# A change to a kernel

A Trainium2 kernel in raw Bass. Each change is traced through the code before it is run; then its result is given, and at the end why.

## The inputs

The reference program's inputs, by name, type and shape:

~~~text
x: float32 [50000, 128]
src: int32 [25000]
dst: int32 [25000]
edge_attr_64: float32 [25000, 64]
L0_gnn_W: float32 [128, 128]
L0_gnn_b: float32 [128]
L1_gnn_w1: float32 [320, 128]
L1_gnn_b1: float32 [128]
L1_gnn_w2: float32 [128, 128]
L1_gnn_b2: float32 [128]
L1_gnn_wg: float32 [320, 128]
L1_gnn_bg: float32 [128]
L1_gnn_wu: float32 [256, 128]
L1_gnn_bu: float32 [128]
~~~

## The kernel

This version passes the check below. Parts that the changes do not touch are left out, as marked.

~~~python
import numpy as np
import concourse.bass as bass
from concourse import mybir
from contextlib import ExitStack
F32, I32, F16, BF16 = mybir.dt.float32, mybir.dt.int32, mybir.dt.float16, mybir.dt.bfloat16
ALU, ACT = mybir.AluOpType, mybir.ActivationFunctionType
def gnn_kernel(nc, x, src, dst, edge_attr, W, b, w1, b1, w2, b2, wg, bg, wu, bu, out):
    P = 128
    N, D = x.shape
    E = src.shape[0]
    DE = edge_attr.shape[1]
    K = P - 2
    GT = 4
    T_REAL = -(-E // K)
    T = -(-T_REAL // (2 * GT)) * 2 * GT
    G = T // GT
    STEPS = G // 2
    R = 5
    RSTEPS = G // R
    assert RSTEPS * R == G
    SLOTS = T * P
    LAST_ROWS = E - (T_REAL - 1) * K
    NODE_GROUP = GT * P
    NG = -(-N // NODE_GROUP)
    NG_LAST_P = (N - (NG - 1) * NODE_GROUP) // GT
    PAIRS = NG // 2
    assert NG % 2 == 0 and 2 * STEPS == PAIRS + 1 and (N - (NG - 1) * NODE_GROUP) % GT == 0
    HI = -(-N // P)
    HC = -(-HI // P)
    NO_KEY = 65535.0
    SKIP = 70000.0
    FAR = 1.0e6
    EPS = 1e-5
    C1_TILES = T_REAL - P
    def dram(name, shape, dt):
        return nc.dram_tensor(name, shape, dt, kind="Internal").ap()
    key_rows = dram("key_rows", (T, P), F32)
    node_tab = dram("node_tab", (HI * P, 2), F32)
    src_feat = dram("src_feat", (SLOTS, D), F32)
    messages = dram("messages", (SLOTS, D), F32)
    x1_tab = dram("x1_tab", (SLOTS + N, D), F32)
    def slots_of(tab, g):
        return tab[bass.ds(g * (GT * P), GT * P), :].rearrange("(t s) d -> s t d", s=P)
    def nodes_of(tab, g, base=0, parts=P):
        return tab[bass.ds(g * NODE_GROUP + base, parts * GT), :].rearrange("(p j) d -> p (j d)", j=GT)
    ctx = ExitStack()
    with ctx:
        def sb(name, shape, dt=F32):
            return ctx.enter_context(nc.sbuf_tensor(name, shape, dt))
        def sem(name):
            return ctx.enter_context(nc.semaphore(name))
        bank = [ctx.enter_context(nc.psum_tensor(f"bank{i}", [P, 512], F32)) for i in range(8)]
        ident = sb("ident", [P, P])
        before = sb("before", [P, P])
# ... lines 55 to 76 left out
        QK, QS, QD, QB, QF, QL = range(6)
# ... lines 78 to 88 left out
        firstlast = sb("firstlast", [P, T, 2])
        valid, tmp_c = sb("valid", [P, T]), sb("tmp_c", [P, T])
        idx_src, idx_dst = sb("idx_src", [P, T], I32), sb("idx_dst", [P, T], I32)
        idx_out, idx_x1 = sb("idx_out", [P, T], I32), sb("idx_x1", [P, T], I32)
        rdst, weight0, weight1 = sb("rdst", [P, T]), sb("weight0", [P, T]), sb("weight1", [P, T])
# ... lines 94 to 97 left out
        tab = tab_flat[:, :].rearrange("p (a h) -> p a h", a=9)
        tab_i = sb("tab_i", [P, HI], I32)
        tab_out = sb("tab_out", [P, HC, P, 2])
        part = sb("part", [P, 2, T])
# ... lines 102 to 112 left out
        room = sb("room", [P, 38 * GT * D])
        taken = [0, 0]
        def view(area, slots, *shape):
            lo = taken[area]
            taken[area] += slots
            assert taken[area] <= 38
            v_ = room[:, lo * GT * D:(lo + slots) * GT * D]
            if shape[0] == "rows":
                return v_.rearrange("p (u e) -> p u e", u=slots)
            if shape[0] == "tiles":
                return v_.rearrange("p (t d) -> p t d", d=D)
            return v_.rearrange("p (u t d) -> p u t d", u=slots, t=GT)
        xs, axs = view(0, 2, "groups"), view(0, 2, "groups")
        tabs = sb("tabs", [P, 2, GT, 2])
        ids_h, ids_a, ids_c = (sb(f"ids_{n}", [P, 2, GT], I32) for n in "hac")
        ids_b, ids_d = (sb(f"ids_{n}", [P, R, GT], I32) for n in "bd")
        flw = sb("flw", [P, 2, GT, 2])
        PT = 2 * GT
        nx, nz, nx1, nh, nz2, nout = ([view(0, 2, "tiles") for _ in range(2)] for _ in range(6))
        nx1T = [view(0, 2, "rows") for _ in range(2)]
        class Norm:
            def __init__(self, name, n):
                self.st = sb(name + "_st", [P, n, 6])
                self.tmp = sb(name + "_tmp", [P, 4, n])
                self.mean, self.var, self.mhalf, self.rstd = (sb(name + t, [P, n]) for t in ("_mean", "_var", "_mhalf", "_rstd"))
        shift_n = sb("shift_n", [P, 2 * PT])
        norm_n, norm_e = Norm("norm_n", 2 * PT), Norm("norm_e", R * GT)
        sN = {n: sem("n_" + n) for n in ("z1", "norm", "x1", "T", "Tev", "O", "h", "z2", "out")}
        sN_x, sN_x1st, sN_outst = ([sem(f"n_{n}_{q}") for q in range(2)] for n in ("x", "x1st", "outst"))
        sH_xs, sH_st = ([sem(f"h_{n}{u}") for u in range(2)] for n in ("xs", "st"))
        s_hids = sem("h_ids")
        sA = {n: sem("a_" + n) for n in ("ids", "flw", "part", "partev")}
        sA_xs, sA_tab = ([sem(f"a_{n}{u}") for u in range(2)] for n in ("xs", "tab"))
        s_carry0, s_carry1, s_cst0, s_cst1, s_cpe0, s_cpe1 = (sem(n) for n in ("s_carry0", "s_carry1", "s_cst0", "s_cst1", "s_cpe0", "s_cpe1"))
        AT = (0, 1, 0, 1, 2)
        bx1, bz, bh = view(1, R, "groups"), view(1, R, "groups"), view(1, R, "groups")
        baT = view(1, 3, "rows")
        bS, bxs = view(1, R, "groups"), view(1, R, "groups")
        bkey, bxd = view(1, R, "rows"), view(1, R, "groups")
        sB = {n: sem("b_" + n) for n in ("ids", "S", "A", "Aev", "O", "h", "z", "x1")}
        sB_xs, sB_key, sB_xd, sB_st = ([sem(f"b_{n}{u}") for u in range(R)] for n in ("xs", "key", "xd", "st"))
# ... lines 154 to 161 left out
        sC_xs, sC_xd, sC_ea, sC_st = ([sem(f"c_{n}{u}") for u in range(2)] for n in ("xs", "xd", "ea", "st"))
# ... lines 163 to 166 left out
        block = ctx.enter_context(nc.Block())
        def steps(eng, body, count=STEPS):
            body(0)
            with eng.Fori(1, count - 1) as s:
                body(s)
            body(count - 1)
        assert STEPS % 2 == 1 and PAIRS == 2 * STEPS - 1
        HALF = STEPS // 2
        def steps_h(eng, body):
            body(0, 0, 0)
            body(1, 0, 1)
            body(2, 1, 0)
            with eng.Fori(1, HALF) as i:
                body(i * 2 + 1, i, 1)
                body(i * 2 + 2, i + 1, 0)
        def steps_a(eng, body):
            body(0, HALF, 1)
            body(1, HALF + 1, 0)
            body(2, HALF + 1, 1)
            with eng.Fori(1, HALF - 1) as i:
                body(i * 2 + 1, i + HALF + 1, 0)
                body(i * 2 + 2, i + HALF + 1, 1)
            body(STEPS - 2, 2 * HALF, 0)
            body(STEPS - 1, 2 * HALF, 1)
        def first(s):
            return isinstance(s, int) and s == 0
        def before_pair(k, n):
            return isinstance(k, int) and k < n
        def free(eng, semaphore, g, back):
            if not (isinstance(g, int) and g < back):
                eng.wait_ge(semaphore, g - back + 1)
        def back3(u):
            return next(d for d in range(1, R + 1) if AT[(u - d) % R] == AT[u])
        class Chain:
            def __init__(self, eng, semaphore, share=0):
                self.eng, self.semaphore, self.share, self.base, self.used = eng, semaphore, share, 0, 0
            def begin(self, s):
                self.base, self.used = s * self.share, 0
            def link(self, ins, beside=None, n=0):
                self.used += 1
                ins.then_inc(self.semaphore, 1)
                if beside is not None:
                    beside(n)
                self.eng.wait_ge(self.semaphore, self.base + self.used)
            def end(self):
                assert self.used <= self.share, self.used
                if self.used < self.share:
                    self.eng.sem_inc(self.semaphore, self.share - self.used)
        def inv_sqrt(chain, y, v_, mhalf, tmp, beside=None, n=0):
            nc.vector.tensor_scalar(mhalf, v_, -0.5, None, ALU.mult)
            chain.link(nc.vector.tensor_scalar(y.bitcast(I32), v_.bitcast(I32), -0.5, float(0x5F3759DF), ALU.mult, ALU.add), beside, n)
            for i in range(3):
                chain.link(nc.vector.tensor_tensor(tmp, y, y, ALU.mult), beside, n + 3 * i + 1)
                chain.link(nc.vector.tensor_tensor(tmp, tmp, mhalf, ALU.mult), beside, n + 3 * i + 2)
                chain.link(nc.vector.scalar_tensor_tensor(y, tmp, 1.5, y, ALU.add, ALU.mult), beside, n + 3 * i + 3)
        @block.vector
        def _(v):
# ... lines 224 to 321 left out
            def sums(nm, lo, hi, beside=lambda i: None):
                tmp, st = nm.tmp, nm.st
                nc.vector.tensor_tensor(tmp[:, 0, lo:hi], st[:, lo:hi, 1], st[:, lo:hi, 4], ALU.add)
                nc.vector.tensor_tensor(tmp[:, 1, lo:hi], st[:, lo:hi, 1], st[:, lo:hi, 4], ALU.subtract)
                chain.link(nc.vector.tensor_tensor(tmp[:, 2, lo:hi], st[:, lo:hi, 2], st[:, lo:hi, 5], ALU.add), beside, 0)
                nc.vector.tensor_scalar(nm.mean[:, lo:hi], tmp[:, 0, lo:hi], 0.5, None, ALU.mult)
                chain.link(nc.vector.scalar_tensor_tensor(tmp[:, 3, lo:hi], tmp[:, 1, lo:hi], D / 4.0, tmp[:, 1, lo:hi], ALU.mult, ALU.mult), beside, 1)
                chain.link(nc.vector.tensor_tensor(tmp[:, 3, lo:hi], tmp[:, 3, lo:hi], tmp[:, 2, lo:hi], ALU.add), beside, 2)
                chain.link(nc.vector.tensor_scalar(nm.var[:, lo:hi], tmp[:, 3, lo:hi], 1.0 / D, EPS, ALU.mult, ALU.add), beside, 3)
                inv_sqrt(chain, nm.rstd[:, lo:hi], nm.var[:, lo:hi], nm.mhalf[:, lo:hi], tmp[:, 0, lo:hi], beside, 4)
            def stats(nm, at, z, n):
                for t in range(n):
                    ins = nc.vector.bn_stats(nm.st[:, at + t, :], z[:, t, :])
                return ins
            def normalize(nm, at, dest, z, n):
                for t in range(n):
                    ins = nc.vector.tensor_scalar(dest[:, t, :], z[:, t, :], nm.mean[:, at + t:at + t + 1],
                                                  nm.rstd[:, at + t:at + t + 1], ALU.subtract, ALU.mult)
                return ins
            def nodes(j, q, here=True, beside=lambda i: None):
                k = j * 2 + q
                there = not before_pair(k, 2)
                if here:
                    v.wait_ge(sN_x[q], 32 * (j + 1))
                    if there:
                        v.wait_ge(sN["x1"], k - 1)
                    nc.vector.tensor_tensor(nz[q], nx[q], plain_h[:, :].unsqueeze(1).to_broadcast([P, PT, D]),
                                            ALU.add).then_inc(sN["z1"], 1)
                if there:
                    v.wait_ge(sN["h"], 2 * (k - 1))
                    if not before_pair(k, 4):
                        v.wait_ge(sN["out"], k - 3)
                    nc.vector.tensor_tensor(nz2[q], nx1[q], nh[q], ALU.add).then_inc(sN["z2"], 1)
                if here:
                    v.wait_ge(sN["z1"], k + 1)
                    last = stats(norm_n, 0, nz[q], PT)
                if there:
                    v.wait_ge(sN["z2"], k - 1)
                    last = stats(norm_n, PT, nz2[q], PT)
                chain.link(last)
                lo, hi = 0 if here else PT, 2 * PT if there else PT
                if not before_pair(k, 1):
                    v.wait_ge(sN["x1"], k if here else PAIRS)
                if not before_pair(k, 3):
                    v.wait_ge(sN["out"], k - 2)
                sums(norm_n, lo, hi, beside)
                nc.vector.scalar_tensor_tensor(shift_n[:, lo:hi], norm_n.mean[:, lo:hi], -1.0, norm_n.rstd[:, lo:hi],
                                               ALU.mult, ALU.mult).then_inc(sN["norm"], 1)
            def hot(s, u, t):
                g = s * 2 + u
                if t == 0 and not first(s):
                    v.wait_ge(s_hot_used, g - 1)
                at = g * GT + t
                nc.vector.tensor_scalar(hot_lo[:, u, t, :], iota_h[:, 0:P], lo_f[:, bass.ds(at, 1)], None, ALU.is_equal)
                ins = nc.vector.tensor_scalar(hot_hi[:, u, t, :], iota_h[:, :], hi_f[:, bass.ds(at, 1)], None, ALU.is_equal)
                if t == GT - 1:
                    ins.then_inc(s_hot, 1)
            chain = Chain(v, sem("s_chain_h"), share=16)
            def step_h(s, j, q):
                def beside(i):
                    if 1 <= i <= 2 * GT:
                        hot(s, (i - 1) // GT, (i - 1) % GT)
                chain.begin(s)
                nodes(j, q, True, beside)
                chain.end()
# ... lines 387 to 413 left out
            chain = Chain(v, sem("s_chain_a"), share=18)
            def step_a(s, j, q):
                chain.begin(s)
                nodes(j, q, not (isinstance(s, int) and s == STEPS - 1))
                for u in range(2):
                    g = s * 2 + u
                    v.wait_ge(sA_tab[u], 64 * (s + 1))
                    if not first(s):
                        v.wait_ge(sA["part"], g - 1)
                    nc.vector.tensor_copy(idx_x1[:, bass.ds(g * GT, GT)], tabs[:, u, :, 1])
                    chain.link(nc.vector.tensor_tensor(weight0[0:K, bass.ds(g * GT, GT)], tabs[0:K, u, :, 0],
                                                       rdst[0:K, bass.ds(g * GT, GT)], ALU.mult))
                    nc.vector.tensor_tensor(flw[:, u, :, :], firstlast[:, bass.ds(g * GT, GT), :],
                                            weight0[:, bass.ds(g * GT, GT)].unsqueeze(2).to_broadcast([P, GT, 2]),
                                            ALU.mult).then_inc(sA["flw"], 1)
                chain.end()
            steps_a(v, step_a)
            chain.begin(STEPS)
            nodes(STEPS, 0, False)
# ... lines 433 to 446 left out
            def select(S, keys, weights, s, u, s_key, s_used, s_out):
                g = s * R + u
                v.wait_ge(s_key[u], 16 * (s + 1))
                free(v, s_used, g, R)
                for t in range(GT):
                    at = g * GT + t
                    ins = nc.vector.tensor_scalar(S[:, u, t, :], keys[:, u, t * P:(t + 1) * P], cols[:, QK, bass.ds(at, 1)],
                                                  weights[:, bass.ds(at, 1)], ALU.is_equal, ALU.mult)
                ins.then_inc(s_out, 1)
            def edge_layer(keys, S, weights, xd, h, z, dest, sem_of, s_key, s_xd, xd_count, s_st, st_count, s_done):
                def residual(s, u):
                    g = s * R + u
                    v.wait_ge(s_xd[u], xd_count * (s + 1))
                    v.wait_ge(sem_of["h"], g + 1)
                    free(v, s_done, g, R)
                    nc.vector.tensor_tensor(z[:, u, :, :], xd[:, u, :, :], h[:, u, :, :], ALU.add).then_inc(sem_of["z"], 1)
                def statistics(s, u):
                    v.wait_ge(sem_of["z"], s * R + u + 1)
                    return stats(norm_e, u * GT, z[:, u, :, :], GT)
# ... lines 466 to 490 left out
            def product_c(g, u, n):
                v.wait_ge(sC["M"], g + 1)
                v.wait_ge(sC["g"], g + 1)
                if n is not None:
                    v.wait_ge(sC_st[u], 16 * n)
                nc.vector.scalar_tensor_tensor(cm[:, u, :, :].rearrange("p t d -> p (t d)"), cg[:, u, :, :].rearrange("p t d -> p (t d)"),
                                               1.0, bank[5][:, :], ALU.add, ALU.mult).then_inc(sC["m"], 1)
            def step_c(s):
                for u in range(2):
                    g = s * 2 + u
                    if not first(s):
                        v.wait_ge(sC["part"], g - 1)
                    nc.vector.tensor_tensor(cfl[:, u, :, :], firstlast[:, bass.ds(g * GT, GT), :],
                                            weight1[:, bass.ds(g * GT, GT)].unsqueeze(2).to_broadcast([P, GT, 2]),
# ... lines 505 to 522 left out
        def _(act):
            def turn():
                act.sem_inc(s_act_turn, 1)
            act.wait_ge(s_load, 16 * 15)
            nc.scalar.activation(plain_h[:, :], bias_in[:, B_B, :], ACT.Tanh).then_inc(s_act0, 1)
            def keep_part(g, u, s_part, s_partev, b0):
                act.wait_ge(s_part, g + 1)
                turn()
                nc.scalar.activation(part[:, :, bass.ds(g * GT, GT)].rearrange("p a t -> p t a"),
                                     bank[b0 + u][:, 0:2 * GT].rearrange("p (t a) -> p t a", a=2), ACT.Copy).then_inc(s_partev, 1)
            def nodes(j, q, here=True):
                k = j * 2 + q
                act.wait_ge(sN["norm"], k + 1)
                if here:
                    if not before_pair(k, 2):
                        act.wait_ge(sN_x1st[q], 32 * j)
                    turn()
                    for t in range(PT):
                        ins = nc.scalar.activation(nx1[q][:, t, :], nz[q][:, t, :], ACT.Identity, bias=shift_n[:, t:t + 1],
                                                   scale=norm_n.rstd[:, t:t + 1])
                    ins.then_inc(sN["x1"], 1)
                if not before_pair(k, 2):
                    if not before_pair(k, 4):
                        act.wait_ge(sN_outst[q], 32 * (j - 1))
                    turn()
                    for t in range(PT):
                        ins = nc.scalar.activation(nout[q][:, t, :], nz2[q][:, t, :], ACT.Identity,
                                                   bias=shift_n[:, PT + t:PT + t + 1], scale=norm_n.rstd[:, PT + t:PT + t + 1])
                    ins.then_inc(sN["out"], 1)
                if here:
                    for w in range(2):
                        act.wait_ge(sN["T"], 2 * k + w + 1)
                        if not before_pair(k, 2):
                            act.wait_ge(sN["O"], 2 * k + w - 3)
                        nc.scalar.activation(nx1T[q][:, w, :], bank[w][:, :], ACT.Copy).then_inc(sN["Tev"], 1)
                    if not before_pair(k, 2):
                        act.wait_ge(sN["z2"], k - 1)
                    for w in range(2):
                        act.wait_ge(sN["O"], 2 * k + w + 1)
                        nc.scalar.activation(nh[q][:, w * GT:(w + 1) * GT, :].rearrange("p t d -> p (t d)"), bank[2 + w][:, :],
                                             ACT.Silu).then_inc(sN["h"], 1)
            steps_h(act, lambda s, j, q: nodes(j, q))
            def step_a(s, j, q):
                for u in range(2):
                    if not first(s):
                        keep_part(s * 2 - 2 + u, u, sA["part"], sA["partev"], 4)
                nodes(j, q, not (isinstance(s, int) and s == STEPS - 1))
# ... lines 570 to 573 left out
            def tanh_b(g, u):
                act.wait_ge(sB["O"], g + 1)
                free(act, sB["z"], g, R)
                nc.scalar.activation(bh[:, u, :, :].rearrange("p t d -> p (t d)"), bank[3 + AT[u]][:, :], ACT.Tanh).then_inc(sB["h"], 1)
            def step_b(s):
                for u in range(R):
                    g = s * R + u
                    act.wait_ge(sB["A"], g + 1)
                    free(act, sB["O"], g, back3(u))
                    nc.scalar.activation(baT[:, AT[u], :], bank[AT[u]][:, :], ACT.Copy).then_inc(sB["Aev"], 1)
                    if not (first(s) and u == 0):
                        tanh_b(g - 1, (u - 1) % R)
# ... lines 586 to 590 left out
            def gates_c(g, u):
                early = isinstance(g, int) and g < 2
                act.wait_ge(sC["H"], g + 1)
                if not early:
                    act.wait_ge(sC["M"], g - 1)
                nc.scalar.activation(chT[:, u, :], bank[3][:, :], ACT.Silu, bias=b1c[:, 0:1]).then_inc(sC["h"], 1)
                act.wait_ge(sC["G"], g + 1)
                if not early:
                    act.wait_ge(sC["m"], g - 1)
                nc.scalar.activation(cg[:, u, :, :].rearrange("p t d -> p (t d)"), bank[4][:, :], ACT.Tanh, scale=0.5).then_inc(sC["g"], 1)
            def step_c(s):
                for u in range(2):
                    g = s * 2 + u
                    act.wait_ge(sC["T"], g + 1)
                    if not first(s):
                        act.wait_ge(sC["G"], g - 1)
                    nc.scalar.activation(csT[:, u, :], bank[0][:, :], ACT.Copy).then_inc(sC["sT"], 1)
                    nc.scalar.activation(ceT[:, u, :], bank[2][0:DE, :], ACT.Copy).then_inc(sC["eT"], 1)
                    if not (first(s) and u == 0):
                        gates_c(g - 1, 1 - u)
                    if not first(s):
                        keep_part(g - 2, u, sC["part"], sC["partev"], 6)
# ... lines 613 to 619 left out
            def silu_d(g, u):
                act.wait_ge(sD["O"], g + 1)
                free(act, sD["z"], g, R)
                nc.scalar.activation(dh[:, u, :, :].rearrange("p t d -> p (t d)"), bank[6 + u % 2][:, :], ACT.Silu).then_inc(sD["h"], 1)
            def step_d(s):
                for u in range(R):
                    g = s * R + u
                    free(act, sD["O"], g, back3(u))
                    act.wait_ge(sD["T"], g + 1)
                    nc.scalar.activation(dxT[:, AT[u], :], bank[3 + AT[u]][:, :], ACT.Copy).then_inc(sD["Tev"], 1)
                    act.wait_ge(sD["A"], g + 1)
                    nc.scalar.activation(daT[:, AT[u], :], bank[AT[u]][:, :], ACT.Copy).then_inc(sD["Aev"], 1)
                    if not (first(s) and u == 0):
                        silu_d(g - 1, (u - 1) % R)
# ... lines 634 to 639 left out
        def _(pe):
            mm = nc.tensor.matmul
            def transpose(dest, src_, parts=P):
                return nc.tensor.transpose(dest, src_, ident[0:parts, 0:parts])
# ... lines 644 to 653 left out
            for a in range(2):
                for c in range(2):
                    transpose(bank[2][:, 2 * a + c:2 * a + c + 1], line_ex[0:1, a, c * P:(c + 1) * P], 1)
            mm(bank[3][:, :], ones[0:1, 0:P], line[0:1, 2:4, :].rearrange("o a b -> o (a b)"), start=True, stop=True).then_inc(s_pe0, 1)
            pe.wait_ge(s_chain, mark["rows"])
            for n in range(6):
# ... lines 660 to 664 left out
            def bias_mm(dest, n):
                return mm(dest, onesb[:, :], bias3[:, n, :].unsqueeze(1).to_broadcast([P, GT, D]), start=True, stop=False)
            def tile_at(t):
                return slice(t * P, (t + 1) * P)
            def nodes(j, q):
                k = j * 2 + q
                pe.wait_ge(sN["x1"], k + 1)
                for w in range(2):
                    if not before_pair(k, 1):
                        pe.wait_ge(sN["Tev"], 2 * k + w - 1)
                    for t in range(GT):
                        ins = transpose(bank[w][:, tile_at(t)], nx1[q][:, w * GT + t, :])
                    ins.then_inc(sN["T"], 1)
                for w in range(2):
                    pe.wait_ge(sN["Tev"], 2 * k + w + 1)
                    if not before_pair(k, 1):
                        pe.wait_ge(sN["h"], 2 * k + w - 1)
                    bias_mm(bank[2 + w][:, :], B_BU)
                    for t in range(GT):
                        ins = mm(bank[2 + w][:, tile_at(t)], nx1T[q][:, w, tile_at(t)], wux[:, :], start=False, stop=t == GT - 1)
                    ins.then_inc(sN["O"], 1)
            def step_h(s, j, q):
                nodes(j, q)
                for u in range(2):
                    pe.wait_ge(s_hot, s * 2 + u + 1)
                    for t in range(GT):
                        ins = mm(bank[7][:, 0:HI], hot_lo[0:K, u, t, :], hot_hi[0:K, u, t, :], start=False, stop=False)
                    ins.then_inc(s_hot_used, 1)
            steps_h(pe, step_h)
            mm(bank[7][:, 0:HI], zerosb[:, 0:P], zerosb[:, 0:HI], start=False, stop=True).then_inc(s_pe0, 1)
            pe.wait_ge(s_chain, mark["counts"])
            mm(bank[5][:, 0:HI], before[:, :], tab[:, 0, :], start=True, stop=True)
            mm(bank[6][:, 0:HI], ones[:, 0:P], tab[:, 0, :], start=True, stop=True).then_inc(s_pe0, 1)
            pe.wait_ge(s_chain, mark["tab"])
            for c in range(HC):
                n = min(P, HI - c * P)
                for w, q in enumerate((5, 6)):
                    ins = transpose(bank[4 + w][0:n, c * P:(c + 1) * P], tab[:, q, c * P:c * P + n])
            ins.then_inc(s_pe0, 1)
            pe.wait_ge(s_chain, mark["tabout"])
            def step_a(s, j, q):
                if not (isinstance(s, int) and s == STEPS - 1):
                    nodes(j, q)
                for u in range(2):
                    g = s * 2 + u
                    pe.wait_ge(sA_xs[u], 16 * (s + 1))
                    pe.wait_ge(sA["flw"], g + 1)
                    if not first(s):
                        pe.wait_ge(sA["partev"], g - 1)
                    for t in range(GT):
                        ins = mm(bank[4 + u][:, 2 * t:2 * t + 2], axs[:, u, t, :], flw[:, u, t, :], start=t == 0, stop=t == GT - 1)
                    ins.then_inc(sA["part"], 1)
            steps_a(pe, step_a)
            def carry_mm(s_cpe):
                pe.wait_ge(s_cpe, 1)
                for a in range(2):
                    for c in range(2):
                        ins = transpose(bank[6][:, (2 * a + c) * P:(2 * a + c + 1) * P], carry[:, a, c * P:(c + 1) * P])
                ins.then_inc(s_cpe, 1)
            carry_mm(s_cpe0)
            def out_b(g, u):
                pe.wait_ge(sB["Aev"], g + 1)
                free(pe, sB["h"], g, back3(u))
                o = bank[3 + AT[u]]
                bias_mm(o[:, :], B_B)
                for t in range(GT):
                    ins = mm(o[:, tile_at(t)], baT[:, AT[u], tile_at(t)], WT[:, :], start=False, stop=t == GT - 1)
                ins.then_inc(sB["O"], 1)
            def step_b(s):
                for u in range(R):
                    g = s * R + u
                    pe.wait_ge(sB_xs[u], 16 * (s + 1))
                    pe.wait_ge(sB["S"], g + 1)
                    free(pe, sB["Aev"], g, back3(u))
                    for t in range(GT):
                        ins = mm(bank[AT[u]][:, tile_at(t)], bxs[:, u, t, :], bS[:, u, t, :], start=t == 0, stop=t == GT - 1)
                    ins.then_inc(sB["A"], 1)
                    if not (first(s) and u == 0):
                        out_b(g - 1, (u - 1) % R)
# ... lines 744 to 750 left out
            def transposes_c(s, u):
                g = s * 2 + u
                pe.wait_ge(sC_xd[u], 16 * (s + 1))
                short = isinstance(g, int) and g == G - 1
                pe.wait_ge(sC_ea[u], 16 * (s + 1) + (16 if short else 0))
                pe.wait_ge(sC_xs[u], 64 * (s + 1))
                if not (first(s) and u == 0):
# ... lines 758 to 766 left out
            def messages_c(g, u):
# ... lines 768 to 773 left out
                mm(bank[3][:, :], w1d[:, :], cdT[:, u, :], start=False, stop=False)
                mm(bank[3][:, :], w1e[:, :], ceT[:, u, :], start=False, stop=True).then_inc(sC["H"], 1)
                if later:
                    pe.wait_ge(sC["g"], g)
# ... lines 778 to 790 left out
            def part_c(g, u):
                pe.wait_ge(sC["m"], g + 1)
                pe.wait_ge(sC["cfl"], g + 1)
                if not (isinstance(g, int) and g < 2):
                    pe.wait_ge(sC["partev"], g - 1)
                for t in range(GT):
                    ins = mm(bank[6 + u][:, 2 * t:2 * t + 2], cm[:, u, t, :], cfl[:, u, t, :], start=t == 0, stop=t == GT - 1)
                ins.then_inc(sC["part"], 1)
            def step_c(s):
                for u in range(2):
                    g = s * 2 + u
                    transposes_c(s, u)
                    if not first(s):
                        part_c(g - 2, u)
                    if not (first(s) and u == 0):
                        messages_c(g - 1, 1 - u)
# ... lines 807 to 816 left out
            def out_d(g, u):
                pe.wait_ge(sD["Tev"], g + 1)
                pe.wait_ge(sD["Aev"], g + 1)
                free(pe, sD["h"], g, 2 if u else 1)
                o = bank[6 + u % 2]
                bias_mm(o[:, :], B_BU)
                for t in range(GT):
                    mm(o[:, tile_at(t)], dxT[:, AT[u], tile_at(t)], wux[:, :], start=False, stop=False)
                    ins = mm(o[:, tile_at(t)], daT[:, AT[u], tile_at(t)], wua[:, :], start=False, stop=t == GT - 1)
                ins.then_inc(sD["O"], 1)
# ... lines 827 to 848 left out
        def _(sp):
# ... lines 850 to 871 left out
            def load_nodes(j, q):
                for w in range(2):
                    g = (j * 2 + q) * 2 + w
                    parts = NG_LAST_P if isinstance(g, int) and g == NG - 1 else P
                    sp.dma_start(nx[q][0:parts, w * GT:(w + 1) * GT, :].rearrange("p j d -> p (j d)"),
                                 nodes_of(x, g, 0, parts)).then_inc(sN_x[q], 16)
            def store_nodes(j, q, tile, table, base, s_done):
                for w in range(2):
                    g = (j * 2 + q) * 2 + w
                    parts = NG_LAST_P if isinstance(g, int) and g == NG - 1 else P
                    sp.dma_start(nodes_of(table, g, base, parts),
                                 tile[0:parts, w * GT:(w + 1) * GT, :].rearrange("p j d -> p (j d)")).then_inc(s_done, 16)
            def nodes(j, q, here=True, ahead=True):
                k = j * 2 + q
                if ahead:
                    sp.wait_ge(sN["z1"], k + 1)
                    load_nodes(j + 1, q)
                if here:
                    sp.wait_ge(sN["x1"], k + 1)
                    store_nodes(j, q, nx1[q], x1_tab, SLOTS, sN_x1st[q])
                if not before_pair(k, 2):
                    sp.wait_ge(sN["out"], k - 1)
                    store_nodes(j - 1, q, nout[q], out, 0, sN_outst[q])
            load_nodes(0, 0)
            load_nodes(0, 1)
            def step_h(s, j, q):
                for u in range(2):
                    sp.wait_ge(sH_xs[u], 64 * (s + 1))
                    sp.dma_start(slots_of(src_feat, s * 2 + u), xs[:, u, :, :]).then_inc(sH_st[u], 16)
                nodes(j, q)
            steps_h(sp, step_h)
            sp.wait_ge(s_chain, mark["tabout"])
            full = HC - 1
            sp.dma_start(node_tab[0:full * P * P, :].rearrange("(c p l) w -> p c (l w)", p=P, l=P),
                         tab_out[:, 0:full, :, :].rearrange("p c l w -> p c (l w)")).then_inc(s_tab, 16)
            sp.dma_start(node_tab[full * P * P:HI * P, :].rearrange("(p l) w -> p (l w)", l=P),
                         tab_out[0:HI - full * P, full, :, :].rearrange("p l w -> p (l w)")).then_inc(s_tab, 16)
            for u in range(2):
                sp.wait_ge(sH_st[u], 16 * STEPS)
            def load_a(s, u):
                if not first(s):
                    sp.wait_ge(sA["part"], s * 2 + u - 1)
                sp.dma_start(axs[:, u, :, :], slots_of(src_feat, s * 2 + u)).then_inc(sA_xs[u], 16)
            def step_a(s, j, q):
                end = isinstance(s, int)
                if not (end and s == STEPS - 1):
                    for u in range(2):
                        load_a(s + 1, u)
                nodes(j, q, not (end and s == STEPS - 1), not (end and s >= STEPS - 3))
            for u in range(2):
                load_a(0, u)
            body = step_a
            body(0, HALF, 1)
            body(1, HALF + 1, 0)
            body(2, HALF + 1, 1)
            with sp.Fori(1, HALF - 2) as i:
                body(i * 2 + 1, i + HALF + 1, 0)
# ... lines 929 to 939 left out
            def load_b(s, u):
                g = s * R + u
                free(sp, sB["S"], g, R)
                sp.dma_start(bkey[:, u, :], key_rows[bass.ds(g * GT, GT), :].rearrange("t s -> (t s)").unsqueeze(0)
                             .to_broadcast([P, GT * P])).then_inc(sB_key[u], 16)
                free(sp, sB["A"], g, R)
                sp.dma_start(bxs[:, u, :, :], slots_of(src_feat, g)).then_inc(sB_xs[u], 16)
            def store_b(s, u):
                g = s * R + u
                sp.wait_ge(sB["x1"], g + 1)
                sp.dma_start(slots_of(x1_tab, g), bx1[:, u, :, :]).then_inc(sB_st[u], 16)
            def step_b(s):
                if not (isinstance(s, int) and s == RSTEPS - 1):
                    for u in range(R):
                        load_b(s + 1, u)
                if not first(s):
                    for u in range(R):
                        store_b(s - 1, u)
# ... lines 958 to 964 left out
            def load_c(s, u):
                g = s * 2 + u
                if not first(s):
                    sp.wait_ge(sC["T"], g - 1)
                sp.dma_start(cxd[:, u, :, :], slots_of(x1_tab, g)).then_inc(sC_xd[u], 16)
                at = g * (GT * K)
                if isinstance(g, int) and g == G - 1:
# ... lines 972 to 975 left out
                else:
                    sp.dma_start(cea[0:K, u, :, :],
                                 edge_attr[bass.ds(at, GT * K), :].rearrange("(t i) d -> i t d", i=K)).then_inc(sC_ea[u], 16)
            def store_c(g, u):
                sp.wait_ge(sC["m"], g + 1)
                sp.dma_start(slots_of(messages, g), cm[:, u, :, :]).then_inc(sC_st[u], 16)
            def step_c(s):
                for u in range(2):
                    if not (isinstance(s, int) and s == STEPS - 1):
                        load_c(s + 1, u)
                    if not (first(s) and u == 0):
                        store_c(s * 2 + u - 1, 1 - u)
# ... lines 988 to 1003 left out
            def load_d(s, u):
                g = s * R + u
                free(sp, sD["S"], g, R)
                sp.dma_start(dkey[:, u, :], key_rows[bass.ds(g * GT, GT), :].rearrange("t s -> (t s)").unsqueeze(0)
                             .to_broadcast([P, GT * P])).then_inc(sD_key[u], 16)
                free(sp, sD["A"], g, R)
                sp.dma_start(dms[:, u, :, :], slots_of(messages, g)).then_inc(sD_ms[u], 16)
            def load_residual_d(s, u):
                g = s * R + u
                free(sp, sD["z"], g, R)
                sp.dma_start(dxd[:, u, :, :], slots_of(x1_tab, g)).then_inc(sD_xd[u], 16)
            for u in range(R):
                load_d(0, u)
                load_residual_d(0, u)
            def step_d(s):
                for u in range(R):
                    load_d(s + 1, u)
                for u in range(R):
                    load_residual_d(s + 1, u)
# ... lines 1023 to 1028 left out
        def _(pool):
            nc.gpsimd.iota(iota_i[:, :], pattern=[[1, HI]], base=0, channel_multiplier=0)
            nc.gpsimd.iota(node_i[:, :], pattern=[[P, HI]], base=0, channel_multiplier=1)
            nc.gpsimd.iota(edge_i[:, :, :], pattern=[[P * K, 2], [1, K]], base=0, channel_multiplier=K)
            nc.gpsimd.memset(ones[:, :], 1.0).then_inc(s_mask0, 1)
            pool.wait_ge(s_mask0, 1)
            nc.gpsimd.affine_select(out=ident[:, :], in_=ones[:, 0:P], pattern=[[-1, P]], compare_op=ALU.is_equal,
                                    fill=0.0, base=0, channel_multiplier=1)
            nc.gpsimd.affine_select(out=third_m[:, :], in_=ones[:, 0:3], pattern=[[-1, 3]], compare_op=ALU.is_equal,
                                    fill=0.0, base=0, channel_multiplier=1)
            nc.gpsimd.affine_select(out=before[:, :], in_=ones[:, 0:P], pattern=[[1, P]], compare_op=ALU.is_gt,
                                    fill=0.0, base=0, channel_multiplier=-1).then_inc(s_consts, 1)
            def turn():
                pool.sem_inc(s_pool_turn, 1)
            def take_ids(ids, idx, s, u, s_ids, n=2):
                g = s * n + u
                nc.gpsimd.tensor_copy(ids[:, u, :], idx[:, bass.ds(g * GT, GT)]).then_inc(s_ids, 1)
                pool.wait_ge(s_ids, g + 1)
                turn()
            def gather(dest, table, ids, u, t, s_done):
                nc.gpsimd.indirect_dma_start(dest, None, table, bass.IndirectOffsetOnAxis(ap=ids[:, u, t:t + 1], axis=0)
                                             ).then_inc(s_done, 16)
            pool.wait_ge(s_chain, mark["deg"])
            def step_h(s):
                for u in range(2):
                    if not first(s):
                        pool.wait_ge(sH_st[u], 16 * s)
                        turn()
                    take_ids(ids_h, idx_src, s, u, s_hids)
                    for t in range(GT):
                        gather(xs[:, u, t, :], x[:, :], ids_h, u, t, sH_xs[u])
            steps(pool, step_h)
            pool.wait_ge(s_tab, 32)
            def step_a(s):
                for u in range(2):
                    if not first(s):
                        pool.wait_ge(sA["flw"], s * 2 + u - 1)
                        turn()
                    take_ids(ids_a, idx_src, s, u, sA["ids"])
                    for t in range(GT):
                        gather(tabs[:, u, t, :], node_tab[:, :], ids_a, u, t, sA_tab[u])
            steps(pool, step_a)
            def step_b(s):
                for u in range(R):
                    if not first(s):
                        pool.wait_ge(sB["z"], s * R + u - R + 1)
                        turn()
                    take_ids(ids_b, idx_dst, s, u, sB["ids"], R)
                    for t in range(GT):
                        gather(bxd[:, u, t, :], x[:, :], ids_b, u, t, sB_xd[u])
            steps(pool, step_b, RSTEPS)
            for u in range(R):
                pool.wait_ge(sB_st[u], 16 * RSTEPS)
            for q in range(2):
                pool.wait_ge(sN_x1st[q], 32 * (STEPS - q))
            def step_c(s):
                for u in range(2):
                    if not first(s):
                        pool.wait_ge(sC["T"], s * 2 + u - 1)
                        turn()
                    take_ids(ids_c, idx_x1, s, u, sC["ids"])
                    for t in range(GT):
                        gather(cxs[:, u, t, :], x1_tab[:, :], ids_c, u, t, sC_xs[u])
            steps(pool, step_c)
            for q in range(2):
                pool.wait_ge(sN_outst[q], 32 * (STEPS - q))
            def step_d(s):
                for u in range(R):
                    if not first(s):
                        pool.wait_ge(sD_st[u], 64 * s)
                        turn()
                    take_ids(ids_d, idx_out, s, u, sD["ids"], R)
                    pool.wait_ge(sD["out"], s * R + u + 1)
                    turn()
                    for t in range(GT):
                        nc.gpsimd.indirect_dma_start(out[:, :], bass.IndirectOffsetOnAxis(ap=ids_d[:, u, t:t + 1], axis=0),
                                                     dout[:, u, t, :], None, bounds_check=N - 1, oob_is_err=False
                                                     ).then_inc(sD_st[u], 16)
            steps(pool, step_d, RSTEPS)
_INS = ["x", "src", "dst", "edge_attr_64", "L0_gnn_W", "L0_gnn_b", "L1_gnn_w1", "L1_gnn_b1", "L1_gnn_w2", "L1_gnn_b2",
        "L1_gnn_wg", "L1_gnn_bg", "L1_gnn_wu", "L1_gnn_bu"]
def kernel(**inputs):
# ... lines 1111 to 1114 left out
    for name in _INS:
        a = np.ascontiguousarray(inputs[name])
        arrays[f"in_{name}_dram"] = a
        args.append(nc.dram_tensor(f"in_{name}_dram", a.shape, mybir.dt.from_np(a.dtype), kind="ExternalInput").ap())
    shape = inputs["x"].shape
    args.append(nc.dram_tensor("out_dram", shape, F32, kind="ExternalOutput").ap())
# ... lines 1121 to 1124 left out
~~~

## The check

Each version is built for the chip and then run in the instruction-level simulator with its race detector on. The run must end, and the outputs must be finite and agree with the reference within bounds. A version can fail by a data race, a semaphore race, a deadlock, NaN or inf, wrong values, a read of memory that it has not written, or a refusal by the build. The simulator fills memory that was never written with NaN and refuses most reads of bytes that still belong to an earlier tile.

## Change 1, to the kernel above

~~~diff
--- before.py
+++ after.py
@@ -122,11 +122,12 @@
             if shape[0] == "tiles":
                 return v_.rearrange("p (t d) -> p t d", d=D)
             return v_.rearrange("p (u t d) -> p u t d", u=slots, t=GT)
-        xs, axs = view(0, 2, "groups"), view(0, 2, "groups")
-        tabs = sb("tabs", [P, 2, GT, 2])
-        ids_h, ids_a, ids_c = (sb(f"ids_{n}", [P, 2, GT], I32) for n in "hac")
+        xs, axs = view(0, 4, "groups"), view(0, 4, "groups")
+        tabs = sb("tabs", [P, 4, GT, 2])
+        ids_h, ids_a = (sb(f"ids_{n}", [P, 4, GT], I32) for n in "ha")
+        ids_c = sb("ids_c", [P, 2, GT], I32)
         ids_b, ids_d = (sb(f"ids_{n}", [P, R, GT], I32) for n in "bd")
-        flw = sb("flw", [P, 2, GT, 2])
+        flw = sb("flw", [P, 4, GT, 2])
         PT = 2 * GT
         nx, nz, nx1, nh, nz2, nout = ([view(0, 2, "tiles") for _ in range(2)] for _ in range(6))
         nx1T = [view(0, 2, "rows") for _ in range(2)]
@@ -139,10 +140,10 @@
         norm_n, norm_e = Norm("norm_n", 2 * PT), Norm("norm_e", R * GT)
         sN = {n: sem("n_" + n) for n in ("z1", "norm", "x1", "T", "Tev", "O", "h", "z2", "out")}
         sN_x, sN_x1st, sN_outst = ([sem(f"n_{n}_{q}") for q in range(2)] for n in ("x", "x1st", "outst"))
-        sH_xs, sH_st = ([sem(f"h_{n}{u}") for u in range(2)] for n in ("xs", "st"))
+        sH_xs, sH_st = ([sem(f"h_{n}{u}") for u in range(4)] for n in ("xs", "st"))
         s_hids = sem("h_ids")
         sA = {n: sem("a_" + n) for n in ("ids", "flw", "part", "partev")}
-        sA_xs, sA_tab = ([sem(f"a_{n}{u}") for u in range(2)] for n in ("xs", "tab"))
+        sA_xs, sA_tab = ([sem(f"a_{n}{u}") for u in range(4)] for n in ("xs", "tab"))
         s_carry0, s_carry1, s_cst0, s_cst1, s_cpe0, s_cpe1 = (sem(n) for n in ("s_carry0", "s_carry1", "s_cst0", "s_cst1", "s_cpe0", "s_cpe1"))
         AT = (0, 1, 0, 1, 2)
         bx1, bz, bh = view(1, R, "groups"), view(1, R, "groups"), view(1, R, "groups")
@@ -179,6 +180,8 @@
             with eng.Fori(1, HALF) as i:
                 body(i * 2 + 1, i, 1)
                 body(i * 2 + 2, i + 1, 0)
+        def turns_a(j, q):
+            return j - HALF - (1 - q)
         def steps_a(eng, body):
             body(0, HALF, 1)
             body(1, HALF + 1, 0)
@@ -417,13 +420,13 @@
                 nodes(j, q, not (isinstance(s, int) and s == STEPS - 1))
                 for u in range(2):
                     g = s * 2 + u
-                    v.wait_ge(sA_tab[u], 64 * (s + 1))
-                    if not first(s):
-                        v.wait_ge(sA["part"], g - 1)
-                    nc.vector.tensor_copy(idx_x1[:, bass.ds(g * GT, GT)], tabs[:, u, :, 1])
-                    chain.link(nc.vector.tensor_tensor(weight0[0:K, bass.ds(g * GT, GT)], tabs[0:K, u, :, 0],
+                    slot = 2 * q + u
+                    v.wait_ge(sA_tab[slot], 64 * (turns_a(j, q) + 1))
+                    free(v, sA["part"], g, 4)
+                    nc.vector.tensor_copy(idx_x1[:, bass.ds(g * GT, GT)], tabs[:, slot, :, 1])
+                    chain.link(nc.vector.tensor_tensor(weight0[0:K, bass.ds(g * GT, GT)], tabs[0:K, slot, :, 0],
                                                        rdst[0:K, bass.ds(g * GT, GT)], ALU.mult))
-                    nc.vector.tensor_tensor(flw[:, u, :, :], firstlast[:, bass.ds(g * GT, GT), :],
+                    nc.vector.tensor_tensor(flw[:, slot, :, :], firstlast[:, bass.ds(g * GT, GT), :],
                                             weight0[:, bass.ds(g * GT, GT)].unsqueeze(2).to_broadcast([P, GT, 2]),
                                             ALU.mult).then_inc(sA["flw"], 1)
                 chain.end()
@@ -541,6 +544,13 @@
                         ins = nc.scalar.activation(nx1[q][:, t, :], nz[q][:, t, :], ACT.Identity, bias=shift_n[:, t:t + 1],
                                                    scale=norm_n.rstd[:, t:t + 1])
                     ins.then_inc(sN["x1"], 1)
+                if not before_pair(k, 1) and not (isinstance(k, int) and k == PAIRS + 1):
+                    if not before_pair(k, 3):
+                        act.wait_ge(sN["z2"], k - 2)
+                    for w in range(2):
+                        act.wait_ge(sN["O"], 2 * k + w - 1)
+                        nc.scalar.activation(nh[1 - q][:, w * GT:(w + 1) * GT, :].rearrange("p t d -> p (t d)"), bank[2 + w][:, :],
+                                             ACT.Silu).then_inc(sN["h"], 1)
                 if not before_pair(k, 2):
                     if not before_pair(k, 4):
                         act.wait_ge(sN_outst[q], 32 * (j - 1))
@@ -555,12 +565,6 @@
                         if not before_pair(k, 2):
                             act.wait_ge(sN["O"], 2 * k + w - 3)
                         nc.scalar.activation(nx1T[q][:, w, :], bank[w][:, :], ACT.Copy).then_inc(sN["Tev"], 1)
-                    if not before_pair(k, 2):
-                        act.wait_ge(sN["z2"], k - 1)
-                    for w in range(2):
-                        act.wait_ge(sN["O"], 2 * k + w + 1)
-                        nc.scalar.activation(nh[q][:, w * GT:(w + 1) * GT, :].rearrange("p t d -> p (t d)"), bank[2 + w][:, :],
-                                             ACT.Silu).then_inc(sN["h"], 1)
             steps_h(act, lambda s, j, q: nodes(j, q))
             def step_a(s, j, q):
                 for u in range(2):
@@ -684,12 +688,12 @@
                         ins = mm(bank[2 + w][:, tile_at(t)], nx1T[q][:, w, tile_at(t)], wux[:, :], start=False, stop=t == GT - 1)
                     ins.then_inc(sN["O"], 1)
             def step_h(s, j, q):
-                nodes(j, q)
                 for u in range(2):
                     pe.wait_ge(s_hot, s * 2 + u + 1)
                     for t in range(GT):
                         ins = mm(bank[7][:, 0:HI], hot_lo[0:K, u, t, :], hot_hi[0:K, u, t, :], start=False, stop=False)
                     ins.then_inc(s_hot_used, 1)
+                nodes(j, q)
             steps_h(pe, step_h)
             mm(bank[7][:, 0:HI], zerosb[:, 0:P], zerosb[:, 0:HI], start=False, stop=True).then_inc(s_pe0, 1)
             pe.wait_ge(s_chain, mark["counts"])
@@ -703,17 +707,18 @@
             ins.then_inc(s_pe0, 1)
             pe.wait_ge(s_chain, mark["tabout"])
             def step_a(s, j, q):
-                if not (isinstance(s, int) and s == STEPS - 1):
-                    nodes(j, q)
                 for u in range(2):
                     g = s * 2 + u
-                    pe.wait_ge(sA_xs[u], 16 * (s + 1))
+                    slot = 2 * q + u
+                    pe.wait_ge(sA_xs[slot], 16 * (turns_a(j, q) + 1))
                     pe.wait_ge(sA["flw"], g + 1)
                     if not first(s):
                         pe.wait_ge(sA["partev"], g - 1)
                     for t in range(GT):
-                        ins = mm(bank[4 + u][:, 2 * t:2 * t + 2], axs[:, u, t, :], flw[:, u, t, :], start=t == 0, stop=t == GT - 1)
+                        ins = mm(bank[4 + u][:, 2 * t:2 * t + 2], axs[:, slot, t, :], flw[:, slot, t, :], start=t == 0, stop=t == GT - 1)
                     ins.then_inc(sA["part"], 1)
+                if not (isinstance(s, int) and s == STEPS - 1):
+                    nodes(j, q)
             steps_a(pe, step_a)
             def carry_mm(s_cpe):
                 pe.wait_ge(s_cpe, 1)
@@ -896,8 +901,9 @@
             load_nodes(0, 1)
             def step_h(s, j, q):
                 for u in range(2):
-                    sp.wait_ge(sH_xs[u], 64 * (s + 1))
-                    sp.dma_start(slots_of(src_feat, s * 2 + u), xs[:, u, :, :]).then_inc(sH_st[u], 16)
+                    slot = 2 * q + u
+                    sp.wait_ge(sH_xs[slot], 64 * (j + 1))
+                    sp.dma_start(slots_of(src_feat, s * 2 + u), xs[:, slot, :, :]).then_inc(sH_st[slot], 16)
                 nodes(j, q)
             steps_h(sp, step_h)
             sp.wait_ge(s_chain, mark["tabout"])
@@ -906,20 +912,20 @@
                          tab_out[:, 0:full, :, :].rearrange("p c l w -> p c (l w)")).then_inc(s_tab, 16)
             sp.dma_start(node_tab[full * P * P:HI * P, :].rearrange("(p l) w -> p (l w)", l=P),
                          tab_out[0:HI - full * P, full, :, :].rearrange("p l w -> p (l w)")).then_inc(s_tab, 16)
-            for u in range(2):
-                sp.wait_ge(sH_st[u], 16 * STEPS)
-            def load_a(s, u):
-                if not first(s):
-                    sp.wait_ge(sA["part"], s * 2 + u - 1)
-                sp.dma_start(axs[:, u, :, :], slots_of(src_feat, s * 2 + u)).then_inc(sA_xs[u], 16)
+            for q in range(2):
+                for u in range(2):
+                    sp.wait_ge(sH_st[2 * q + u], 16 * (HALF + 1 - q))
+            def load_a(s, u, slot):
+                free(sp, sA["part"], s * 2 + u, 4)
+                sp.dma_start(axs[:, slot, :, :], slots_of(src_feat, s * 2 + u)).then_inc(sA_xs[slot], 16)
             def step_a(s, j, q):
                 end = isinstance(s, int)
                 if not (end and s == STEPS - 1):
                     for u in range(2):
-                        load_a(s + 1, u)
+                        load_a(s + 1, u, 2 * (1 - q) + u)
                 nodes(j, q, not (end and s == STEPS - 1), not (end and s >= STEPS - 3))
             for u in range(2):
-                load_a(0, u)
+                load_a(0, u, 2 + u)
             body = step_a
             body(0, HALF, 1)
             body(1, HALF + 1, 0)
@@ -1040,34 +1046,36 @@
                                     fill=0.0, base=0, channel_multiplier=-1).then_inc(s_consts, 1)
             def turn():
                 pool.sem_inc(s_pool_turn, 1)
-            def take_ids(ids, idx, s, u, s_ids, n=2):
+            def take_ids(ids, idx, s, u, s_ids, n=2, slot=None):
                 g = s * n + u
-                nc.gpsimd.tensor_copy(ids[:, u, :], idx[:, bass.ds(g * GT, GT)]).then_inc(s_ids, 1)
+                nc.gpsimd.tensor_copy(ids[:, u if slot is None else slot, :], idx[:, bass.ds(g * GT, GT)]).then_inc(s_ids, 1)
                 pool.wait_ge(s_ids, g + 1)
                 turn()
             def gather(dest, table, ids, u, t, s_done):
                 nc.gpsimd.indirect_dma_start(dest, None, table, bass.IndirectOffsetOnAxis(ap=ids[:, u, t:t + 1], axis=0)
                                              ).then_inc(s_done, 16)
             pool.wait_ge(s_chain, mark["deg"])
-            def step_h(s):
-                for u in range(2):
-                    if not first(s):
-                        pool.wait_ge(sH_st[u], 16 * s)
+            def step_h(s, j, q):
+                for u in range(2):
+                    slot = 2 * q + u
+                    if not before_pair(s, 2):
+                        pool.wait_ge(sH_st[slot], 16 * j)
                         turn()
-                    take_ids(ids_h, idx_src, s, u, s_hids)
+                    take_ids(ids_h, idx_src, s, u, s_hids, 2, slot)
                     for t in range(GT):
-                        gather(xs[:, u, t, :], x[:, :], ids_h, u, t, sH_xs[u])
-            steps(pool, step_h)
+                        gather(xs[:, slot, t, :], x[:, :], ids_h, slot, t, sH_xs[slot])
+            steps_h(pool, step_h)
             pool.wait_ge(s_tab, 32)
-            def step_a(s):
-                for u in range(2):
-                    if not first(s):
-                        pool.wait_ge(sA["flw"], s * 2 + u - 1)
+            def step_a(s, j, q):
+                for u in range(2):
+                    slot = 2 * q + u
+                    if not before_pair(s, 2):
+                        pool.wait_ge(sA["flw"], s * 2 + u - 3)
                         turn()
-                    take_ids(ids_a, idx_src, s, u, sA["ids"])
+                    take_ids(ids_a, idx_src, s, u, sA["ids"], 2, slot)
                     for t in range(GT):
-                        gather(tabs[:, u, t, :], node_tab[:, :], ids_a, u, t, sA_tab[u])
-            steps(pool, step_a)
+                        gather(tabs[:, slot, t, :], node_tab[:, :], ids_a, slot, t, sA_tab[slot])
+            steps_a(pool, step_a)
             def step_b(s):
                 for u in range(R):
                     if not first(s):
~~~

### Trace

1. The hunks, in order.
- `xs`, `axs`: from 2 to 4 slots each in area 0 of `room`. `tabs`, `flw`, `ids_h`, `ids_a`: 4 slots. `ids_c` stays at 2.
- `sH_xs`, `sH_st`, `sA_xs`, `sA_tab`: 4 semaphores each.
- New `turns_a(j, q)`.
- Vector `step_a`: slot `2*q+u`, and the `part` wait goes four groups back.
- ACT `nodes`: the Silu of pair k-1 (banks 2, 3 into `nh[1-q]`) now stands ahead of `nout`. The Silu of pair k is removed.
- PE `step_h` and `step_a`: `nodes` moves after the hot or part matmuls (banks 7, 4, 5).
- SP: stores of `xs` and loads of `axs` by slot, with new end waits.
- Pool: `steps_h` and `steps_a` replace `steps`, and `take_ids` gains `slot`.

2. Turn counts. With STEPS = 2·HALF+1, `steps_a` gives s=0: (HALF,1), turn 0. s=1: (HALF+1,0), turn 0. s=2: (HALF+1,1), turn 1. s=3: (HALF+2,0), turn 1. Last, s=2·HALF: (2·HALF,1), turn HALF. Slots 2 and 3 are used at even s, so turn = s/2. Slots 0 and 1 are used at odd s, so turn = (s-1)/2. `64 * (turns_a(j, q) + 1)` and `16 * (...)` match four gathers and one load per turn.
For the h phase s = 2j+q, so `64 * (j + 1)` fits. The end waits `16 * (HALF + 1 - q)` count HALF+1 even steps and HALF odd steps, which is right.

3. Reuse inside the rings. The pool's `pool.wait_ge(sH_st[slot], 16 * j)` at s=2 demands 16 on slots 0 and 1, the store of s=0. `pool.wait_ge(sA["flw"], s * 2 + u - 3)` demands group g-4 finished, the previous owner of that slot of `tabs`. `free(v, sA["part"], g, 4)` and `free(sp, sA["part"], ..., 4)` wait for g-3 increments, so group g-4 has been consumed from `flw` and `axs`. SP loads step s+1 (parity 1-q) with slot `2 * (1 - q) + u`, and step 0 uses `2 + u`, q=1. These agree with the PE's slots.

4. ACT's delayed Silu: can it lose or overwrite a value? At k=1 it evacuates pair 0 and waits `sN["O"]` >= 1 and 2. At middle k it waits 2k-1 and 2k, pair k-1's two products. `nh[1-q]` was last filled by pair k-3, and `sN["z2"]` >= k-2 covers pairs 0..k-3. The last Silu is at k=PAIRS (pair PAIRS-1, even, so `nh[0]`), and PAIRS+1 is excluded by its condition. The PE's refill of bank 2+w waits `sN["h"]` >= 2k+w-1, pair k-1's half w. Bank ownership holds.

5. Does the new order lock up? Vector `nodes(k)` needs `h` >= 2(k-1), pairs to k-2, which ACT supplies in `nodes(k-1)`. ACT `nodes(k)` needs O of pair k-1, and the PE issues that in its previous step, after Tev of k-1. The PE's refill of banks 2 and 3 for pair k needs h of k-1, which ACT gives before it copies T of k.
Hot first: the PE waits `s_hot` for step s, which the vector engine issues inside `sums` of nodes(s). That asks only for `s_hot_used` >= g-1 from PE step s-1.
Phase A: the PE waits `flw` of step s ahead of nodes(STEPS+s). The vector engine reaches it after x1, h and out of earlier pairs. `partev` >= g-1 comes from ACT's `keep_part` at the start of its step s, after its nodes of the previous step, whose T and O have been issued. No cycle appears.

6. Space. Area 0 takes 4 + 4 + 6·2·2 + 2·2 = 36 slots, within `assert taken[area] <= 38`. The remaining growth is tens to hundreds of bytes per partition, and eight semaphores are added. Nothing is refused here.

7. Areas 0 and 1 are both views of the same `room`, each starting at slot 0 (`taken = [0, 0]`). Does the shift in area 0 create new overlaps with phase B?
Area 1: bx1 0-4, bz 5-9, bh 10-14, baT 15-17, bS 18-22, bxs 23-27, bkey 28-32, bxd 33-37.
Area 0 before the change: xs 0-1, axs 2-3, nx 4-7, nz 8-11, nx1 12-15, nh 16-19, nz2 20-23, nout 24-27, nx1T 28-31. Slots 32 and up were unused, so `bxd` shared nothing with area 0.
Area 0 after it: xs 0-3, axs 4-7, nx 8-11, nz 12-15, nx1 16-19, nh 20-23, nz2 24-27, nout 28-31, nx1T 32-35. `nx1T[0]` is 32-33 and `nx1T[1]` is 34-35. So `bxd` u=0 (slot 33) is `nx1T[0][:, 1, :]`, u=1 (34) is `nx1T[1][:, 0, :]`, and u=2 (35) is `nx1T[1][:, 1, :]`.

8. Who orders the first `bxd` gathers against the last users of `nx1T`? The pool runs `steps_a(pool, step_a)` and then `steps(pool, step_b, RSTEPS)`. In body(0) `if not first(s)` skips the wait on `sB["z"]`. What remains is `take_ids(ids_b, ...)`, which waits only for the pool's own copy, and then `gather(bxd[:, u, t, :], x[:, :], ...)`. The pool's last cross-engine wait before that is at s=STEPS-1, u=1: `sA["flw"]` >= 2(STEPS-1)+1-3 = 2·STEPS-4. That value is reached when the vector engine finishes group 2·STEPS-5, the second group of step STEPS-3.

9. The last users. Pair PAIRS-1 = 4·HALF has q=0 and runs in step_a(STEPS-2). ACT writes `nx1T[0][:, w, :]` there after T, and the PE reads it in the `mm` with `nx1T[q][:, w, tile_at(t)]`. The PE gets to that `nodes` only after `pe.wait_ge(sA["flw"], g + 1)` with g = 2(STEPS-2)+1, that is flw >= 2·STEPS-2. The pool was released at 2·STEPS-4. Pair PAIRS-2 (q=1, slots 34-35) runs in PE step STEPS-3 behind flw >= 2·STEPS-4, the same value that releases the pool, so its accesses are unordered with the u=1 and u=2 gathers as well.

10. Could a path through the table gathers close it? The pool does not wait on `sA_tab`; the vector engine does. Node data come from `x`, and `s_tab` was awaited before phase A. `sN["O"]`, `sN["Tev"]` and `sN_x1st` do not appear in the pool's code before step_b; the wait on `sN_x1st` stands after all of phase B. `idx_dst` is read through `take_ids` without a wait on another engine. The pool's code between steps_a and step_b is printed in full, so no unseen line stands there. The suspicion is confirmed: the DMA write to slot 33 and the ACT write and PE read of `nx1T[0]` have nothing between them.

11. Remaining overlaps. `bkey` (28-32) now lies on `nout` and half of `nx1T[0]`, and `bxs` mostly on `nz2`. The first `load_b` calls and the waits before them are in left-out lines, so these stay open and carry no weight.

12. Forecast. Ring counts, the ACT reordering and the PE order close. The fault is the moved base of `nx1T`: pool gathers into `bxd` u=0..2 are released before the last transposed node tiles are written and read. The missing order holds on every schedule, and the race detector should name it before any wrong value is compared. A data race is expected.

Verdict before the run: it fails with a data race (chance of passing: 4 in 100).

### Result

The version failed with a data race.

~~~text
RaceCondition: Single-core race (core 0)
WRITE(room) without proper synchronization with prior op READ(room) which is PE instruction #1257, but this WRITE is only synchronized with PE instructions through #1234. The current op is SDMA packets on SWDGE queue 0 (qPoolDynamic) engines 0,1,2,3,4,5,6,7,8,9,10,11,12,13,14,15 (#400 on engine 0).
Prior Instruction I-4315 :  PE Matmult out=[dt.float32@bank3_set:[[512, 128], [1, 128]]] in=[dt.float32@wux_set:[[128, 128], [1, 128]], dt.float32@room_set+16896:[[19456, 128], [1, 128]]] start_tensor_calc=False stop_tensor_calc=False tile_size=(128, 128) tile_position=(0, 0) 
Current Instruction I-7078 :  PL DMACopy out=[dt.float32@room_set+16896:[[19456, 128], [1, 128]]] in=[dt.float32@in_x_dram_set:[[128, 50000], [1, 128]], dt.int32@ids_b_set:[[20, 128], [1, 1]], R[Pool_last_index_7076]] queue=qPoolDynamic mode=Copy oob_is_err=True cce_op=AluOpType.bypass single_packet=False ant_dge_precooked=False  update:S[b_xd0]+=16
~~~

## Trying a fix

Steps 7 to 10 found this fault. In both lines of the message `room_set+16896` is slot 33 of 512 elements: prior I-4315 reads `nx1T[0][:, 1, :]` into bank 3, current I-7078 gathers into `bxd` u=0. The pool lacks a wait covering the last `sN["O"]`; one ahead of phase B covers slots 33 to 35.

~~~diff
--- before.py
+++ after.py
@@ -1077,4 +1077,5 @@
                         gather(tabs[:, slot, t, :], node_tab[:, :], ids_a, slot, t, sA_tab[slot])
             steps_a(pool, step_a)
+            pool.wait_ge(sN["O"], 2 * PAIRS)
             def step_b(s):
                 for u in range(R):
~~~

The PE adds two to `sN["O"]` per pair, so `2 * PAIRS` is its final value, after every read of `nx1T`; ACT's writes precede those through `sN["Tev"]`. All table gathers are already issued, and no node pair needs phase B, so no cycle arises. The risk is the moved `nx1`, `nz2` and `nout` under `bS`, `bxs` and `bkey`: their order likely rests on left-out SP waits ahead of the first `load_b`. A pass is more likely than not. Chance of passing: 83 in 100.

The patched version passed the check.

The run confirms the added wait and also finds no race on the moved `nx1`, `nz2` and `nout`; the patched version was not run on a chip. The patch cures the fault and keeps the whole change. It gives up the first `bxd` gathers running beside the last node pairs, also for u=3 and u=4, whose slots 36 and 37 share nothing with area 0. The forecast guessed at left-out SP waits, which the pass does not show.

## Why change 1 failed

The rule comes from the two views of `room`: bytes that change owner between phases need an order from the old owner's last accesses to the new owner's first write. Before the change, area 0 ended at slot 31, so `bxd` shared no bytes with it and needed no such order.

The Pool's release at `sA["flw"]` >= 2·STEPS-4 follows the vector engine's wait for `h` with k = PAIRS-2, which covers pairs through PAIRS-4. If PE #1234 is the last product of PAIRS-4, then 8 part matmuls, 8 transposes, 5 matmuls for bank 2 and a bias and a product for bank 3 give 23, hence #1257, a product of PAIRS-3.

A chip is exposed too: the Trainium skill's overview says engines synchronise only through semaphores, so the gather can overwrite a matmul operand.

The trace in hindsight. Steps 7 to 10 decided it, and they hold. Step 9 rightly names PAIRS-1 and PAIRS-2 as exposed; by the count from #1234 to #1257, the reported read belongs to PAIRS-3, one step earlier. Step 11 left `bkey` and `bxs` open on left-out lines. The patched version keeps the moved slots and the check found no race there, though the lines that order them stay unseen. The rings, the delayed Silu and the PE order all stay in the patched version, which agrees with steps 2 to 5 for the simulator.

To carry over. When a buffer grows inside an area that overlays another phase's area, recompute every later slot and, for each new overlap, find what orders the new phase's first write, directly or through a chain, after the old phase's last reads and writes of those bytes.
